# A change to a kernel

A Trainium2 kernel in raw Bass. Each change is traced through the code before it is run; then its result is given, and at the end why.

## The inputs

From the reference program:

~~~python
kernel_name = 'mk_seq_postln_d2_jaxref_r8_f1d74d'
~~~

The reference program's inputs, by name, type and shape:

~~~text
L0_attn_hidden_states: float32 [2, 2048, 128]
L0_attn_conv_w: float32 [128, 4]
L0_attn_Wq: float32 [128, 64]
L0_attn_Wk: float32 [128, 64]
L0_attn_Wv: float32 [128, 128]
L0_attn_Wb: float32 [128, 4]
L0_attn_Wg: float32 [128, 128]
L0_attn_norm_w: float32 [32]
L0_attn_Wo: float32 [128, 128]
L0_ffn_gate_w: float32 [128, 8]
L0_ffn_w1: float32 [8, 128, 512]
L0_ffn_b1: float32 [8, 512]
L0_ffn_w2: float32 [8, 512, 128]
L0_ffn_b2: float32 [8, 128]
L1_attn_wq_w: float32 [128, 128]
L1_attn_wq_b: float32 [128]
L1_attn_wk_w: float32 [128, 128]
L1_attn_wk_b: float32 [128]
L1_attn_wv_w: float32 [128, 128]
L1_attn_wv_b: float32 [128]
L1_attn_wo_w: float32 [128, 128]
L1_attn_wo_b: float32 [128]
L1_ffn_Wr: float32 [128, 8]
L1_ffn_br: float32 [8]
L1_ffn_W1: float32 [8, 128, 256]
L1_ffn_W3: float32 [8, 128, 256]
L1_ffn_W2: float32 [8, 256, 128]
~~~

## The kernel

This version passes the check below. Parts that the changes do not touch are left out, as marked.

~~~python
from contextlib import ExitStack
import concourse.bass as bass
from concourse import mybir
F32 = mybir.dt.float32
U32 = mybir.dt.uint32
I32 = mybir.dt.int32
ALU = mybir.AluOpType
ACT = mybir.ActivationFunctionType
AX = mybir.AxisListType
P = 128
B, L, D = 2, 2048, 128
BLOCKS = B * L // P
PER = BLOCKS // B
H, DK, DV = 4, 16, 32
QK = H * DK
CH = 32
SUB = 16
NC = P // CH
KC = 3
WID = 2 * QK + 2 * D + H
RW = DV + DK
E = 8
EPS = 1e-5
def spread(ap, n):
    return ap.unsqueeze(len(ap.shape)).broadcast_to([*ap.shape, n])
# ... lines 26 to 41 left out
GROUPS = B * PER // 4
QKW = 2 * QK
MAGIC = 1597463007.0
def blocks_of(g):
    n = (g % B) * PER + 4 * (g // B)
    return slice(n, n + 4)
# ... lines 48 to 50 left out
    at = (g % B) * L + (g // B) * 512
# ... lines 52 to 69 left out
    to, of = halves(now.rearrange("p (b h) c -> p b h c", b=B)), halves(all_steps)
# ... lines 71 to 74 left out
def stage_project(nc, io, sb):
    with ExitStack() as st:
        def tmp(name, shp):
            return st.enter_context(nc.sbuf_tensor(name, shp, F32))
        def sem(name):
            return take(nc, name)
        def bank(name, shp):
            return st.enter_context(nc.psum_tensor(name, shp, F32))
        x, vk, kq, kqT, gk, gateT, mb, ident = (sb[n] for n in ("r", "vk", "kq", "kqT", "gk", "gateT", "mb", "ident"))
        mask_s, eye, ones_h = sb["mask_s"], sb["eye"], sb["ones_h"]
        xT = tmp("xT", [D, B, KC + L])
# ... lines 86 to 99 left out
        wT, b_q, b_k, b_v, b_o, tri, of_j, of_jd, b_qj, S = (sb["l_" + n] for n in (
            "wT", "b_q", "b_k", "b_v", "b_o", "tri", "of_j", "of_jd", "b_qj", "S"))
        n = H * SUB * SUB
        A, T = (sb["spare"][:, i * n:(i + 1) * n].rearrange("p (i h j) -> p i h j", h=H, j=SUB) for i in range(2))
        prod, w_raw = sb["spare"][:, 2 * n:2 * n + H * 64], sb["spare"][:, 3 * n:3 * n + 4 * D].rearrange("p (i d) -> p i d", d=D)
        vk_now, kq_now, gk_now, tinv = sb["vk_now"], sb["kq_now"], sb["gk_now"], sb["tinv"]
        l_in, l_const, l_masks, l_ps = sem("l_in"), sem("l_const"), sem("l_masks"), sem("l_ps")
        a_in, t_set, i_step, t_stored, back, now_in = (sem(n) for n in ("a_in", "t_set", "i_step", "t_stored", "back", "now_in"))
# ... lines 108 to 408 left out
NH, LC = 16, 64
DH = D // NH
HALF = PER // 2 * P
def half_of(dram, b, u):
    at = b * L + u * HALF
# ... lines 414 to 416 left out
def clear_inverse(pool, T, done):
    flat = T[:, :, :, :].rearrange("p j h i -> p (j h i)")
# ... lines 419 to 434 left out
def stage_delta(nc, io, sb, a_stored, first_back, router, router_in, o_in, gated, squared):
    with ExitStack() as st:
        def tmp(name, shp):
            return st.enter_context(nc.sbuf_tensor(name, shp, F32))
        def sem(name):
            return take(nc, name)
        def bank(name, shp):
            return st.enter_context(nc.psum_tensor(name, shp, F32))
        vk, kq, kqT, gk, mb, tinv, oT = (sb[n] for n in ("vk", "kq", "kqT", "gk", "mb", "tinv", "oT"))
# ... lines 444 to 448 left out
        on = [tmp(f"on{i}", [P, NC, B, 2 * CH]) for i in range(2)]
        mt, qe = tmp("mt", [P, NC, B, CH]), tmp("qe", [P, B, NC, CH])
        S = tmp("S", [P, NC, B, DV])
        psY = bank("d_psY", [P, 2, 512])
        psC, psS, psO = bank("d_psC", [P, NC, 512]), bank("d_psS", [P, B, DV]), bank("d_psO", [P, B, P])
        vk_in, kq_in, gk_in, y_ps, y_sb, z_ps, z_sb, w_ps, uw_done, c_ps, on_done, qe_done, s_ps, s_sb, o_ps, const = (
            sem(n) for n in ("vk_in", "kq_in", "gk_in", "y_ps", "y_sb", "z_ps", "z_sb", "w_ps", "uw_done", "c_ps", "on_done",
                             "qe_done", "s_ps", "s_sb", "o_ps", "d_const"))
        passed, ones_set = sem("passed"), sem("ones_set")
# ... lines 458 to 460 left out
        a_in, t_set, i_step, t_stored, back = (sem(n) for n in ("j_a_in", "j_t_set", "j_step", "j_t_stored", "j_back"))
# ... lines 462 to 480 left out
        with nc.Block() as block:
# ... lines 482 to 517 left out
            def _(pool):
                pool.wait_ge(first_back, 16 * B)
                for t in range(PER):
                    if t == PER // 2:
                        pool.wait_ge(back, 16 * B)
                    for i, used in ((0, y_ps), (1, w_ps)):
                        if t:
                            pool.wait_ge(used, t)
                        for b in range(B):
                            n = t + b * PER
                            ins = pool.tensor_tensor(tb[i][:, b], tinv[:, n].rearrange("p (h i) -> p h i", h=H).unsqueeze(2).broadcast_to([P, H, 2, SUB]),
# ... lines 529 to 559 left out
            def _(pe):
# ... lines 561 to 573 left out
                def across(t, start):
# ... lines 575 to 578 left out
                    for bh in IN_TURN:
                        for c in range(NC):
                            at = key(place(c, bh % H))
# ... lines 582 to 588 left out
                def per_chunk(t, b):
# ... lines 590 to 592 left out
                    for h in range(H):
                        bh, at = b * H + h, seat(b * H + h)
# ... lines 595 to 598 left out
                    for h in range(H):
                        bh, at = b * H + h, seat(b * H + h)
# ... lines 601 to 604 left out
                    for h in range(H):
                        bh, at = b * H + h, seat(b * H + h)
# ... lines 607 to 710 left out
def stage_close_delta(nc, io, sb, w, v, router, w_in, v_in, gated, squared):
    with ExitStack() as st:
        def tmp(name, shp):
            return st.enter_context(nc.sbuf_tensor(name, shp, F32))
        def sem(name):
            return take(nc, name)
        def bank(name, shp):
            return st.enter_context(nc.psum_tensor(name, shp, F32))
        oT, gateT, r, ident, x = (sb[n] for n in ("oT", "gateT", "r", "ident", "x"))
        wo, nw, pick, lift, eps, logits = (sb[n] for n in ("wo", "nw", "pick", "lift", "eps", "logits"))
        wn = tmp("c_wn", [H * DV, D])
        xs = [tmp(f"c_xs{i}", [P, 512]) for i in range(2)]
        rs = tmp("c_rs", [P, GROUPS // 2, P])
        stats = tmp("c_stats", [P, GROUPS, 4, 6])
        mean, gap, m2, ve, sd, rstd, shift = (tmp(f"c_{n}", [P, GROUPS, 4]) for n in ("mean", "gap", "m2", "ve", "sd", "rstd", "shift"))
        psB, psO, psT = ([bank(f"c_ps{n}{i}", [P, 512]) for i in range(2)] for n in ("B", "O", "T"))
        psL, psM = bank("c_psL", [P, B, PER, E]), bank("c_psM", [P, GROUPS // 2, P])
        m_ps, m_root, m_inv, b_ps, scaled, o_ps, r_done, wn_done = (sem(f"c_{n}") for n in (
            "m_ps", "m_root", "m_inv", "b_ps", "scaled", "o_ps", "r_done", "wn_done"))
        s_step, ve_done, rooted, stat_done, n_done, t_ps, t_sb, l_ps = (sem(f"c_{n}") for n in (
# ... lines 731 to 736 left out
        with nc.Block() as block:
# ... lines 738 to 753 left out
            def _(act):
# ... lines 755 to 764 left out
                def normalise(g):
                    act.wait_ge(stat_done, [i for i, (lo, hi) in enumerate(SETS) if lo <= g < hi][0] + 1)
                    for k in range(4):
                        n = blocks_of(g).start + k
                        ins = act.activation(x[:, n], r[:, n], ACT.Identity, scale=rstd[:, g, k:k + 1], bias=shift[:, g, k:k + 1])
# ... lines 770 to 848 left out
            def _(dve):
# ... lines 850 to 853 left out
                def scale(g):
# ... lines 855 to 861 left out
                def tally(g):
                    dve.wait_ge(r_done, g + 1)
                    for k in range(4):
                        ins = nc.vector.bn_stats(stats[:, g, k], r[:, blocks_of(g).start + k])
# ... lines 866 to 921 left out
TILES = (B * L + E * (P - 1)) // P
def stage_single(nc, io, sb, tag, w_in, wa, wb, b2):
    F = io["L0_ffn_w1"].shape[2]
    NF = F // P
    PACK = 8
# ... lines 927 to 929 left out
    with ExitStack() as st:
        def tmp(name, shp, dt=F32):
            return st.enter_context(nc.sbuf_tensor(f"{tag}_{name}", shp, dt))
        def sem(name):
            return take(nc, f"{tag}_{name}")
        def bank(name, shp):
            return st.enter_context(nc.psum_tensor(f"{tag}_{name}", shp, F32))
        lg, xe, ident, slot_of = sb["logits"], sb["xe"], sb["ident"], sb["slot"]
# ... lines 938 to 940 left out
        before, ones = tmp("before", [P, P], F16), tmp("ones", [P, P], F16)
        tri = tmp("tri", [BLOCKS, BLOCKS + 1])
# ... lines 943 to 954 left out
        xT = [tmp(f"xT{i}", [D, P]) for i in range(2)]
# ... lines 956 to 959 left out
        stats, mv = tmp("stats", [P, TILES, 6]), tmp("mv", [P, TILES, 2])
# ... lines 961 to 963 left out
        psX, psR, psC = bank("psX", [P, 512]), bank("psR", [P, 512]), bank("psC", [P, 512])
        const, step, exped, weighed, selected, counted, upto_done, placed, split, hot, hot_col, found, decoded, numbered, packed, read, stored = (sem(n) for n in (
            "const", "step", "exped", "weighed", "selected", "counted", "upto_done", "placed", "split", "hot", "hot_col", "found", "decoded", "numbered", "packed",
            "read", "stored"))
        b1_in, b1_ps, b1_done, y_done, var, spread_of, rooted = (sem(n) for n in ("b1_in", "b1_ps", "b1_done", "y_done", "var", "spread_of", "rooted"))
        up_in = [sem(f"up_in{i}") for i in range(WDEEP)]
        row_in = [sem(f"row_in{i}") for i in range(ROWS)]
        x_ps, x_sb, h_ps, h_done, y_ps, z_done, n_done, sent = (sem(n) for n in (
            "x_ps", "x_sb", "h_ps", "h_done", "y_ps", "z_done", "n_done", "sent"))
        x_dram, outs = io["xe_dram"], io["outs0"].rearrange("(n p) d -> p n d", p=P)
        def every(ap, n):
            return ap.unsqueeze(1).broadcast_to([ap.shape[0], n, ap.shape[1]])
        def expert(eng, g):
            at = eng.value_load(words[0:1, g // PACK:g // PACK + 1], min_val=0, max_val=2 ** 24 - 1) if g % PACK == 0 else expert.word[eng]
            expert.word[eng] = at
            return (at >> (3 * (g % PACK))) & (E - 1)
        expert.word = {}
        ps_place = psH[0][:, 0:2].rearrange("p k l -> p (k l)")
        ps_count, ps_total, ps_words, ps_found = psX[0:BLOCKS, 0:E], psC[:, 0:E], psR[0:1, 256:256 + WORDS], psR[:, 0:TILES]
        with nc.Block() as block:
# ... lines 984 to 989 stand in the diff
                sp.wait_ge(w_in, 16 * 3)
                sp.wait_ge(read, 1)
                for g in range(TILES + LAG):
# ... lines 993 to 997 left out
                    if g >= LAG:
                        sp.wait_ge(n_done, g - LAG + 1)
                        sp.dma_start(outs[:, g - LAG], z[:, g - LAG]).then_inc(sent, 16)
# ... lines 1001 to 1006 stand in the diff
                pool.iota(col_no[:, :], pattern=[[1, TILES]], base=0, channel_multiplier=0, allow_small_or_imprecise_dtypes=True)
                pool.iota(pos_no[:, :], pattern=[[1, P]], base=0, channel_multiplier=0, allow_small_or_imprecise_dtypes=True)
                pool.iota(code[:, :], pattern=[[P, BLOCKS]], base=-B * L // 2, channel_multiplier=1, allow_small_or_imprecise_dtypes=True)
# ... lines 1010 to 1014 left out
                pool.memset(tri[:, :], 1.0)
                pool.memset(xe[:, :, D + 1:XW], 0.0)
# ... lines 1017 to 1020 left out
                pool.affine_select(out=tri[:, :], in_=tri[:, :], compare_op=ALU.is_ge, fill=0.0, base=-1, pattern=[[1, BLOCKS + 1]],
# ... lines 1022 to 1026 left out
                for vw in sb["l_vw"]:
                    pool.memset(vw[:, :, :, :], 0.0)
                pool.wait_ge(split, 2)
                for c in range(BLOCKS // CUT):
                    n = slice(c * CUT, c * CUT + CUT)
                    pool.tensor_tensor(at_col[:, n], is_col[:, n], spread(code[:, n], TILES), ALU.mult).then_inc(hot_col, 1)
                pool.wait_ge(decoded, 1)
                pool.wait_ge(stored, 16)
                def gather(g):
                    if g >= LEAD:
                        pool.wait_ge(x_ps, g - LEAD + 1)
                    if g >= ROWS:
                        pool.wait_ge(z_done, g - ROWS + 1)
                    pool.indirect_dma_start(out=row[g % ROWS][:, :], out_offset=None, in_=x_dram,
                                            in_offset=bass.IndirectOffsetOnAxis(ap=read_at[:, g:g + 1], axis=0)).then_inc(row_in[g % ROWS], 16)
                def root(g):
                    pool.wait_ge(var, g + 1)
                    pool.tensor_scalar(ve[:, g:g + 1], mv[:, g, 1:2], EPS, None, ALU.add).then_inc(spread_of, 1)
                    pool.wait_ge(spread_of, g + 1)
                    pool.tensor_tensor(rs[:, g:g + 1], ve[:, g:g + 1], power[:, :], ALU.pow).then_inc(rooted, 1)
                for g in range(TILES + ROWS):
                    if g < TILES:
                        gather(g)
                    if g >= ROWS:
                        root(g - ROWS)
                for i in range(ROWS):
                    pool.wait_ge(row_in[i], 16 * ((TILES - 1 - i) // ROWS + 1))
            @block.tensor
            def _(pe):
                pe.wait_ge(b1_in, 16)
                nc.tensor.transpose(psY[0][:, 0:E * NF], b1_rows[:, :], ident[0:E * NF, 0:E * NF]).then_inc(b1_ps, 1)
                pe.wait_ge(const, 2 + PACK)
                pe.wait_ge(selected, 1)
                for e in range(E):
                    mm = nc.tensor.matmul(ps_count[:, e:e + 1], sel[:, :, e], ones[:, 0:1], start=True, stop=True)
                mm.then_inc(counted, 1)
# ... lines 1063 to 1075 left out
                def x_up(g):
# ... lines 1077 to 1079 left out
                    nc.tensor.transpose(psX[:, 0:P], row[g % ROWS][:, 0:D], ident[:, :]).then_inc(x_ps, 1)
                def up(g):
# ... lines 1082 to 1085 left out
                    for f in range(NF):
                        mm = nc.tensor.matmul(psH[g % 3][:, f], up_w[g % WDEEP][:, f * P:(f + 1) * P], xT[g % 2][:, :], start=True, stop=True)
                    mm.then_inc(h_ps, 1)
                def down(g, who):
# ... lines 1090 to 1095 left out
                    mm.then_inc(y_ps, 1)
# ... lines 1097 to 1109 left out
            def _(act):
# ... lines 1111 to 1113 left out
                act.activation(b1[:, :], psY[0][:, 0:E * NF], ACT.Copy).then_inc(b1_done, 1)
# ... lines 1115 to 1135 left out
            def _(dve):
# ... lines 1137 to 1149 left out
                v.tensor_tensor(sel[:, :, :], every(rank[:, :], BLOCKS), spread(key[:, :], E), ALU.is_equal).then_inc(selected, 1)
                dve.wait_ge(exped, 2)
                link(v.tensor_reduce(den[:, :], ex[:, :, :], AX.X, ALU.add))
                v.reciprocal(xe[:, :, D], den[:, :]).then_inc(weighed, 1)
                dve.wait_ge(counted, 1)
                v.tensor_tensor(upto[:, :, :], every(ps_count, BLOCKS + 1), spread(tri[:, :], E), ALU.mult).then_inc(upto_done, 1)
# ... lines 1156 to 1170 left out
                v.tensor_tensor(is_col[:, :, :], every(col_no[:, :], BLOCKS), spread(col_h[:, :], TILES), ALU.is_equal).then_inc(split, 1)
                for c in range(BLOCKS // CUT):
                    n = slice(c * CUT, c * CUT + CUT)
                    v.tensor_tensor(at_pos[:, n], every(pos_no[:, :], CUT), spread(pos_h[:, n], P), ALU.is_equal).then_inc(hot, 1)
# ... lines 1175 to 1182 left out
                def add(g):
                    who, rw = expert(dve, g), row[g % ROWS]
                    dve.wait_ge(y_ps, g + 1)
                    if g:
                        dve.wait_ge(z_done, g)
                    v.tensor_tensor(y[:, :], psY[g % 2][:, 0:D], b2[:, bass.ds(who, 1)].rearrange("p a d -> p (a d)"), ALU.add).then_inc(y_done, 1)
                    dve.wait_ge(y_done, g + 1)
                    v.scalar_tensor_tensor(z[:, g], y[:, :], rw[:, D:D + 1], rw[:, 0:D], ALU.mult, ALU.add).then_inc(z_done, 1)
                    dve.wait_ge(z_done, g + 1)
                    link(v.bn_stats(stats[:, g], z[:, g]))
                    v.bn_aggr(mv[:, g], stats[:, g]).then_inc(var, 1)
                def normalise(g):
                    dve.wait_ge(rooted, g + 1)
                    v.tensor_scalar(z[:, g], z[:, g], mv[:, g, 0:1], rs[:, g:g + 1], ALU.subtract, ALU.mult).then_inc(n_done, 1)
# ... lines 1197 to 1201 left out
                    if g >= 2:
                        normalise(g - 2)
def stage_attend(nc, io, sb, router, br_in):
# ... lines 1205 to 1210 stand in the diff
            return st.enter_context(nc.sbuf_tensor(f"l_{name}", shp, F32))
        def sem(name):
            return take(nc, f"l_{name}")
# ... lines 1214 to 1222 stand in the diff
        kT = [tmp(f"kT{i}", [D, 4, P]) for i in range(2)]
        kt = [tmp(f"kt{i}", [P, 4, D]) for i in range(2)]
        A = [t.rearrange("p (r k j l) -> p r k j l", r=R, k=2, j=NJ) for t in rooms[2:4]]
# ... lines 1226 to 1242 stand in the diff
            at = g // B % 2
            if c == 0:
                return S[:, g % B, 1 - at, 3, 1]
            return S[:, g % B, at, (c - 1) // 2, (c - 1) % 2]
        def half(ch):
            return slice(ch * C, (ch + 1) * C)
        def quad(r):
            return slice(32 * r, 32 * r + 32)
        with nc.Block() as block:
            @block.sync
            def _(sp):
                sp.dma_start(sb["br1"][:, :], io["L1_ffn_br"].rearrange("(a e) -> a e", a=1).broadcast_to([P, E])).then_inc(br_in, 16)
                sp.wait_ge(br_in, 16)
            @block.gpsimd
            def _(pool):
                def gather(g):
                    for n in range(blocks_of(g).start, blocks_of(g).stop):
                        pool.indirect_dma_start(out=xe[:, n, 0:D], out_offset=None, in_=io["outs0"],
                                                in_offset=bass.IndirectOffsetOnAxis(ap=slot[:, n:n + 1], axis=0)).then_inc(row_in[g], 16)
                def add_bias(g):
# ... lines 1263 to 1268 stand in the diff
                        add_bias(g - 2)
                add_bias(G - 2)
# ... lines 1271 to 1276 stand in the diff
                        pe.wait_ge(v_sb, g)
                    for k in range(4):
                        mm = nc.tensor.transpose(psR[0][:, k], xe[:, blocks_of(g).start + k, 0:D], ident[:, :])
                    mm.then_inc(x_ps, 1)
                def queries(g):
                    pe.wait_ge(x_sb, g + 1)
                    nc.tensor.matmul(flat(psR[0][:, :, :]), wT[:, 0], flat(xT[:, :, :]), start=True, stop=True).then_inc(q_ps, 1)
                def keys(g):
                    pe.wait_ge(q_half, g + 1)
                    nc.tensor.matmul(flat(psR[0][:, :, :]), wT[:, 1], flat(xT[:, :, :]), start=True, stop=True).then_inc(k_ps, 1)
                def turn_keys(g):
                    pe.wait_ge(k_sb, g + 1)
                    if g >= 2:
                        pe.wait_ge(z_done, g - 1)
                    elif g:
                        pe.wait_ge(d_sb, g)
                    for k in range(4):
                        mm = nc.tensor.transpose(psR[1][:, k], kT[g % 2][:, k], ident[:, :])
                    mm.then_inc(kt_ps, 1)
# ... lines 1296 to 1302 stand in the diff
                    if pair == 0:
                        pe.wait_ge(q_half, g + 1)
                        pe.wait_ge(k_sb, g + 1)
                    if n:
                        pe.wait_ge(a_sb, R * n)
                    for k in range(2):
                        for r in range(R):
                            for ch in range(2):
                                c = 4 * pair + 2 * k + ch
                                mm = nc.tensor.matmul(psA[r][half(ch), k], kT[g % 2][quad(r), 2 * pair + k, half(ch)],
                                                      qm[g % 2][quad(r), c].rearrange("p j l -> p (j l)"), start=True, stop=True)
                            if k:
                                mm.then_inc(a_ps, 1)
                def deltas(g):
                    pe.wait_ge(kt_sb, g + 1)
                    pe.wait_ge(v_sb, g + 1)
                    for k in range(4):
                        for n, rows in enumerate((half(0), slice(0, P))):
                            for r in range(R):
                                mm = nc.tensor.matmul(psR[1][quad(r), k, 32 * n:32 * n + 32], kt[g % 2][rows, k, quad(r)],
                                                      vw[g % 2][rows, k, 1 + NJ * r:1 + NJ * r + NJ, 0:DH], start=True, stop=True)
                    mm.then_inc(d_ps, 1)
                def attend(g, k):
                    pair = k // 2
                    if k == 0 and g:
                        pe.wait_ge(o_sb, g)
                    pe.wait_ge(s_sb, 4 * g + k + 1)
                    for ch in range(2):
                        for r in range(R):
                            nc.tensor.matmul(psO[quad(r), ch, half(k)], state_of(g, 2 * k + ch)[quad(r)], qT[g % 3][quad(r), 2 * k + ch],
                                             start=(k == 0), stop=False, skip_group_check=True)
                    if k % 2 == 0:
                        pe.wait_ge(a_sb, UNITS * g + R * pair + R)
                    for j in range(NJ):
                        for r in range(R):
                            for ch in range(2):
                                at = 4 * DH * (1 + NJ * r + j) - DH * j
                                mm = nc.tensor.matmul(psO[quad(r), ch, half(k)],
                                                      vw[g % 2][half(ch), k].rearrange("p h c -> p (h c)")[:, at:at + 4 * DH],
                                                      A[pair][half(ch), r, k % 2, j], start=False, stop=(j == NJ - 1), skip_group_check=True)
                    if k % 2:
                        mm.then_inc(o_ps, 1)
# ... lines 1345 to 1374 stand in the diff
                        turn_x(g + 1)
                    if back:
                        attend(g - 1, 2)
                    if ahead:
                        queries(g + 1)
                    if now:
                        deltas(g)
                    if back:
# ... lines 1383 to 1397 stand in the diff
                    if ahead:
                        values(g + 1)
                        turn_keys(g + 1)
            @block.scalar
            def _(act):
                def copy_x(g):
                    act.wait_ge(x_ps, g + 1)
                    act.activation(flat(xT[:, :, :]), flat(psR[0][:, :, :]), ACT.Copy).then_inc(x_sb, 1)
                def copy_q(g):
                    act.wait_ge(q_ps, g + 1)
                    if g >= 3:
                        act.wait_ge(o_ps, 2 * (g - 2))
                    act.activation(qT[g % 3][:, :, :].rearrange("p c l -> p (c l)"), flat(psR[0][:, :, :]), ACT.Identity, bias=b_q[:, 0:1])
                    if g >= 2:
                        act.wait_ge(a_ps, UNITS * (g - 1))
                    for j in range(NJ):
                        ins = act.activation(qm[g % 2][:, :, j], psR[0][:, :, :].rearrange("p k (c l) -> p (k c) l", l=C), ACT.Identity,
                                             scale=of_j[:, j:j + 1], bias=b_qj[:, j:j + 1])
                    ins.then_inc(q_half, 1)
                def copy_k(g):
                    act.wait_ge(k_ps, g + 1)
                    act.activation(flat(kT[g % 2][:, :, :]), flat(psR[0][:, :, :]), ACT.Identity, bias=b_k[:, 0:1]).then_inc(k_sb, 1)
                def copy_kt(g):
                    act.wait_ge(kt_ps, g + 1)
                    act.activation(flat(kt[g % 2][:, :, :]), flat(psR[1][:, :, :]), ACT.Copy).then_inc(kt_sb, 1)
                def copy_out(g):
                    act.wait_ge(o_ps, 2 * g + 2)
                    act.activation(oT[:, :, :, :].rearrange("p k c l -> p c k l"), psO[:, :, 0:4 * C].rearrange("p c (k l) -> p c k l", k=4),
                                   ACT.Copy).then_inc(o_sb, 1)
                def root(g):
                    act.wait_ge(var, g + 1)
                    act.activation(sd[:, :], ve[:, :], ACT.Sqrt).then_inc(rooted, 1)
                def normalise(g):
# ... lines 1431 to 1440 stand in the diff
                copy_kt(0)
                for g in range(G + 2):
                    if g + 1 < G:
                        copy_x(g + 1)
                    if g >= 2:
                        normalise(g - 2)
                    if g + 1 < G:
# ... lines 1448 to 1455 stand in the diff
                    if 1 <= g <= G:
                        root(g - 1)
            @block.vector
            def _(dve):
                v = nc.vector
                def mask_scores(g, pair):
                    n = R * (2 * g + pair)
                    if g:
                        dve.wait_ge(o_ps, 2 * g + pair - 1)
                    for r in range(R):
                        dve.wait_ge(a_ps, n + r + 1)
                        v.tensor_tensor(A[pair][:, r].rearrange("p k j l -> p (k j) l"), psA[r][:, :, :].rearrange("p k (j l) -> p (k j) l", l=C),
                                        tri[:, :].unsqueeze(1).broadcast_to([P, 2 * NJ, C]), ALU.mult).then_inc(a_sb, 1)
                def keep_deltas(g):
                    dve.wait_ge(d_ps, g + 1)
                    if g:
                        dve.wait_ge(s_sb, 4 * g)
                    v.tensor_tensor(dS[:, :, :, :], psR[1][:, :, 0:2 * NJ * DH].rearrange("p k (n e) -> p k n e", n=2),
                                    of_jd[:, :].unsqueeze(1).unsqueeze(1).broadcast_to([P, 4, 2, NJ * DH]), ALU.mult).then_inc(d_sb, 1)
                def add_states(g):
                    for k in range(4):
                        if k:
                            dve.wait_ge(s_sb, 4 * g + k)
                        else:
                            dve.wait_ge(d_sb, g + 1)
                        v.tensor_tensor(S[:, g % B, g // B % 2, k], dS[:, k], state_of(g, 2 * k).unsqueeze(1).broadcast_to([P, 2, NJ * DH]),
# ... lines 1482 to 1499 stand in the diff
                        ins = v.bn_aggr(mv[:, k], stats[:, k])
                    ins.then_inc(stat, 1)
                    dve.wait_ge(stat, 2 * g + 2)
                    v.tensor_scalar(ve[:, :], mv[:, :, 1], EPS, None, ALU.add).then_inc(var, 1)
                def invert_root(g):
                    dve.wait_ge(rooted, g + 1)
# ... lines 1506 to 1514 stand in the diff
                    if far:
                        invert_root(g - 2)
                    if now:
                        mask_scores(g, 0)
# ... lines 1519 to 1526 stand in the diff
                        copy_v(g + 1)
                    if 1 <= g <= G:
                        statistics(g - 1)
def stage_chain(nc, io, sb, tag, v_in, br_in, wac, wb):
# ... lines 1531 to 1540 left out
    with ExitStack() as st:
        def tmp(name, shp, dt=F32):
            return st.enter_context(nc.sbuf_tensor(f"{tag}_{name}", shp, dt))
        def sem(name):
            return take(nc, f"{tag}_{name}")
        def sems(name, n=2):
            return [sem(f"{name}{i}") for i in range(n)]
        def bank(name, shp):
            return st.enter_context(nc.psum_tensor(f"{tag}_{name}", shp, F32))
        lg, xe, ident = sb["logits"], sb["xe"], sb["ident"]
# ... lines 1551 to 1560 left out
        before, ones = tmp("before", [P, P], F16), tmp("ones", [P, P], F16)
        tri = tmp("tri", [BLOCKS, BLOCKS + 1])
# ... lines 1563 to 1570 left out
        met, some, nth = tmp("met", [P, E, PAIRS]), tmp("some", [P, E]), tmp("nth", [P, E])
# ... lines 1572 to 1575 left out
        xT = sb["spare"][:, 0:B * L + P].rearrange("p (t l) -> p t l", l=P)
        pre, hT = [tmp(f"pre{i}", [P, NF, P]) for i in range(2)], [tmp(f"hT{i}", [P, NF, P]) for i in range(DEEP)]
        up_w = [tmp(f"up_w{i}", [D, 2 * F]) for i in range(WDEEP)]
        stats, mv = tmp("stats", [P, BLOCKS, 6]), tmp("mv", [P, BLOCKS, 2])
        power, ve, rs, shift = tmp("power", [P, 1]), *(tmp(n, [P, BLOCKS]) for n in ("ve", "rs", "shift"))
        psH = [bank(f"psH{i}", [P, UPS, P]) for i in range(3)]
        psY = [bank(f"psY{i}", [P, 512]) for i in range(3)]
        psX, psR = bank("psX", [P, 512]), bank("psR", [P, 512])
        const, step, exped, owned, recip, g_step, weighed, stored = (sem(n) for n in (
# ... lines 1585 to 1588 left out
        x_ps, x_sb, h_ps, silu, h_done, y_ps, z_done, var, rooted, shifted, n_done, sent = (sem(n) for n in (
# ... lines 1590 to 1608 left out
        with nc.Block() as block:
# ... lines 1610 to 1625 left out
            def _(pool):
                pool.iota(rank[:, :], pattern=[[-1, E]], base=E, channel_multiplier=0, allow_small_or_imprecise_dtypes=True)
                at = 0
# ... lines 1629 to 1652 left out
                held, at = holds[:, :, :].rearrange("p e q -> p (e q)"), 0
# ... lines 1654 to 1693 left out
                at = 0
# ... lines 1695 to 1792 left out
            def _(dve):
# ... lines 1794 to 1832 left out
                for i in range(2):
                    n = slice(i * BLOCKS // 2, (i + 1) * BLOCKS // 2)
                    ins = v.tensor_tensor(picked[:, n], every(first[:, :], BLOCKS // 2), halves_of[i], ALU.add)
# ... lines 1836 to 1868 left out
                def add(i, at, t):
                    z = row[:, bass.ds(t, 1)][:, 0, 0:D]
                    dve.wait_ge(y_ps, i + 1)
                    if i:
                        dve.wait_ge(z_done, i)
                    v.scalar_tensor_tensor(z, psY[i % 3][:, 0:D], flat_row[:, bass.ds(t * XW + at + D, 1)], z, ALU.mult, ALU.add).then_inc(z_done, 1)
                def statistics(t):
                    dve.wait_ge(z_done, done_by(t))
                    link(v.bn_stats(stats[:, t], row[:, t, 0:D]))
                    v.bn_aggr(mv[:, t], stats[:, t]).then_inc(var, 1)
# ... lines 1879 to 1893 left out
def build(nc, io):
# ... lines 1895 to 1897 left out
    with ExitStack() as ctx:
        def keep(name, shp):
            return ctx.enter_context(nc.sbuf_tensor(name, shp, F32))
        sb = {"ident": keep("ident", [P, P]), "r": keep("r", [P, BLOCKS, D])}
# ... lines 1902 to 1904 left out
        for n, shp in (("wT", [D, 4, D]), ("b_q", [D, 1]), ("b_k", [D, 1]), ("b_v", [P, D]), ("b_o", [P, D]), ("tri", [P, LC]), ("of_j", [P, 4]),
                       ("of_jd", [P, 4 * DH]), ("b_qj", [P, 4]), ("S", [P, B, 2, 4, 2, 4 * DH])):
            sb["l_" + n] = keep("l_" + n, shp)
        sb["oT"], sb["gateT"] = sb["spare"][:, 0:B * L].rearrange("p (b l) -> p b l", b=B), sb["spare"][:, B * L:2 * B * L]
# ... lines 1909 to 1911 left out
        router = [keep(f"router{i}", [D, E]) for i in range(2)]
        with ExitStack() as steps:
            def step(name, shp):
                return steps.enter_context(nc.sbuf_tensor(name, shp, F32))
# ... lines 1916 to 1922 left out
            stage_delta(nc, io, sb, *made, router, router_in, o_in, gated, squared)
# ... lines 1924 to 1926 left out
        sb["xe"], sb["logits"] = keep("xe", [P, BLOCKS, XW]), keep("logits", [P, BLOCKS, E])
        sb["x"], sb["br1"] = sb["xe"][:, :, 0:D], keep("br1", [P, E])
        sb["slot"] = ctx.enter_context(nc.sbuf_tensor("slot", [P, BLOCKS], U32))
        w_in, v_in = (take(nc, n) for n in ("m_w_in", "m_v_in"))
# ... lines 1931 to 1936 stand in the diff
            br_in = take(nc, "br_in")
            stage_attend(nc, io, sb, router[1], br_in)
        give_back(nc, (v_in, br_in))
# ... lines 1940 to 1945 left out
    arrays, io = {}, {}
# ... lines 1947 to 1950 left out
        io[short] = nc.dram_tensor(f"in_{name}", a.shape, mybir.dt.from_np(a.dtype), kind="ExternalInput").ap()
# ... lines 1952 to 1955 left out
~~~

## The check

Each version is built for the chip and then run in the instruction-level simulator with its race detector on. The run must end, and the outputs must be finite and agree with the reference within bounds. A version can fail by a data race, a semaphore race, a deadlock, NaN or inf, wrong values, a read of memory that it has not written, or a refusal by the build. The simulator fills memory that was never written with NaN and refuses most reads of bytes that still belong to an earlier tile.

## Change 1, to the kernel above

~~~diff
--- before.py
+++ after.py
@@ -984,6 +984,7 @@
             @block.sync
             def _(sp):
                 sp.dma_start(b1_rows[:, :], io["L0_ffn_b1"].rearrange("e (f p) -> (e f) p", p=P)).then_inc(b1_in, 16)
+                sp.dma_start(sb["l_wo_raw"][:, :], io["L1_wo_w"][:, :]).then_inc(b1_in, 16)
                 sp.wait_ge(weighed, 1)
                 sp.wait_ge(const, 2)
                 sp.dma_start(x_dram.rearrange("(n p) c -> p n c", p=P), xe[:, :, :]).then_inc(stored, 16)
@@ -1001,6 +1002,7 @@
                 for i in range(WDEEP):
                     sp.wait_ge(up_in[i], 16 * ((TILES - 1 - i) // WDEEP + 1))
                 sp.wait_ge(sent, 16 * TILES)
+                sp.wait_ge(b1_in, 32)
             @block.gpsimd
             def _(pool):
                 pool.iota(rank[:, :], pattern=[[-1, E]], base=E, channel_multiplier=0, allow_small_or_imprecise_dtypes=True)
@@ -1205,6 +1207,9 @@
     C, R = LC, 4
     NJ = NH // R
     UNITS = 2 * R
+    DE = D + E
+    def flat(ap):
+        return ap.rearrange("p a d -> p (a d)")
     G = GROUPS
     with ExitStack() as st:
         def tmp(name, shp):
@@ -1214,9 +1219,9 @@
         def bank(name, shp):
             return st.enter_context(nc.psum_tensor(f"l_{name}", shp, F32))
         xe, ident, slot, logits = sb["xe"], sb["ident"], sb["slot"], sb["logits"]
-        wT, b_q, b_k, b_v, b_o, tri, of_j, of_jd, b_qj, vw, S = (sb["l_" + n] for n in (
-            "wT", "b_q", "b_k", "b_v", "b_o", "tri", "of_j", "of_jd", "b_qj", "vw", "S"))
-        xT, xs, z, oT = tmp("xT", [D, 4, P]), tmp("xs", [D, 4, P]), tmp("z", [P, 4, D]), tmp("oT", [D, 4, 2, C])
+        wT, b_q, b_k, b_v, b_o, tri, of_j, of_jd, b_qj, vw, S, wo_raw = (sb["l_" + n] for n in (
+            "wT", "b_q", "b_k", "b_v", "b_o", "tri", "of_j", "of_jd", "b_qj", "vw", "S", "wo_raw"))
+        xT, z, oT = tmp("xT", [D, 4, P]), tmp("z", [P, 4, DE]), tmp("oT", [D, 4, 2, C])
         qT = [tmp(f"qT{i}", [D, 8, C]) for i in range(3)]
         rooms = [sb["spare"][:, i * 4 * 512:(i + 1) * 4 * 512] for i in range(4)]
         qm = [t.rearrange("p (c j l) -> p c j l", c=8, j=NJ) for t in rooms[0:2]]
@@ -1226,17 +1231,20 @@
         dS = tmp("dS", [P, 4, 2, NJ * DH])
         stats, mv, ve, sd, rstd, shift = (tmp(n, shp) for n, shp in (("stats", [P, 4, 6]), ("mv", [P, 4, 2]), ("ve", [P, 4]), ("sd", [P, 4]),
                                                                      ("rstd", [P, 4]), ("shift", [P, 4])))
+        ones_d, rc, b_oT, b_r = tmp("ones_d", [P, P]), tmp("rc", [D, E]), tmp("b_oT", [D, P]), tmp("b_r", [P, E])
+        wv_r, wo_r, zl = tmp("wv_r", [D, DE]), tmp("wo_r", [D, DE]), tmp("zl", [P, 4, E])
         psA = [bank(f"psA{r}", [P, 2, NJ * C]) for r in range(R)]
         psO = bank("psO", [P, 2, 512])
         psR = [bank(f"psR{i}", [P, 4, P]) for i in range(2)]
+        wide_v, wide_y = (flat(psR[i][:, :, :])[:, 0:3 * DE].rearrange("p (k d) -> p k d", k=3) for i in range(2))
+        last_v, last_y = (psO[:, i, 4 * C:4 * C + DE] for i in range(2))
+        ones_set, mean_ps, rc_done, prep_ps, v_wide, prepared = (sem(n) for n in ("ones_set", "mean_ps", "rc_done", "prep_ps", "v_wide", "prepared"))
         row_in = [sem(f"row_in{g}") for g in range(G)]
         x_ps, x_sb, xb_done, q_ps, k_ps, k_sb, kt_ps, kt_sb, v_ps, v_sb = (sem(n) for n in (
             "x_ps", "x_sb", "xb_done", "q_ps", "k_ps", "k_sb", "kt_ps", "kt_sb", "v_ps", "v_sb"))
-        a_ps, a_sb, d_ps, d_sb, s_sb, q_half, o_ps, o_sb, y_ps, z_done, stat, var, rooted, inv, shifted, xn_done, t_ps, t_sb, l_ps, l_sb = (sem(n) for n in (
+        a_ps, a_sb, d_ps, d_sb, s_sb, q_half, o_ps, o_sb, y_ps, z_done, stat, var, rooted, inv, shifted, xn_done, l_sb = (sem(n) for n in (
             "a_ps", "a_sb", "d_ps", "d_sb", "s_sb", "q_half", "o_ps", "o_sb", "y_ps", "z_done", "stat", "var", "rooted", "inv", "shifted", "xn_done",
-            "t_ps", "t_sb", "l_ps", "l_sb"))
-        def flat(ap):
-            return ap.rearrange("p a d -> p (a d)")
+            "l_sb"))
         def xe_of(g):
             return xe[:, blocks_of(g), 0:D]
         def state_of(g, c):
@@ -1263,6 +1271,7 @@
                     pool.wait_ge(row_in[g], 64)
                     pool.wait_ge(x_ps, g + 1)
                     pool.tensor_tensor(xe_of(g), xe_of(g), b_o[:, :].unsqueeze(1).broadcast_to([P, 4, D]), ALU.add).then_inc(xb_done, 1)
+                pool.memset(ones_d[:, :], 1.0 / D).then_inc(ones_set, 1)
                 for g in range(G):
                     gather(g)
                     if g >= 2:
@@ -1271,6 +1280,13 @@
                 add_bias(G - 1)
             @block.tensor
             def _(pe):
+                def prepare():
+                    pe.wait_ge(ones_set, 1)
+                    nc.tensor.matmul(psA[0][:, 0, 0:E], ones_d[:, :], router[:, :], start=True, stop=True).then_inc(mean_ps, 1)
+                    nc.tensor.transpose(psA[1][:, 0, 0:P], b_o[:, :], ident[:, :]).then_inc(mean_ps, 1)
+                    pe.wait_ge(rc_done, 2)
+                    nc.tensor.matmul(psA[2][:, 0, 0:E], wo_raw[:, :], rc[:, :], start=True, stop=True)
+                    nc.tensor.matmul(psA[3][:, 0, 0:E], b_oT[:, :], rc[:, :], start=True, stop=True).then_inc(prep_ps, 1)
                 def turn_x(g):
                     pe.wait_ge(row_in[g], 64)
                     if g:
@@ -1296,7 +1312,7 @@
                 def values(g):
                     pe.wait_ge(k_sb, g + 1)
                     for k in range(4):
-                        mm = nc.tensor.matmul(psR[0][:, k], xT[:, k], wT[:, 2], start=True, stop=True)
+                        mm = nc.tensor.matmul(wide_v[:, k] if k < 3 else last_v, xT[:, k], wv_r[:, :], start=True, stop=True)
                     mm.then_inc(v_ps, 1)
                 def scores(g, pair):
                     n = 2 * g + pair
@@ -1345,30 +1361,19 @@
                 def output(g):
                     pe.wait_ge(o_sb, g + 1)
                     pe.wait_ge(d_sb, min(g + 2, G))
-                    if g:
-                        pe.wait_ge(l_sb, g)
                     for k in range(4):
-                        mm = nc.tensor.matmul(psR[1][:, k], oT[:, k].rearrange("p c l -> p (c l)"), wT[:, 3], start=True, stop=True)
+                        mm = nc.tensor.matmul(wide_y[:, k] if k < 3 else last_y, oT[:, k].rearrange("p c l -> p (c l)"), wo_r[:, :], start=True, stop=True)
                     mm.then_inc(y_ps, 1)
-                def turn_normed(g):
-                    pe.wait_ge(xn_done, 4 * g + 4)
-                    pe.wait_ge(z_done, g + 1)
-                    pe.wait_ge(d_sb, min(g + 3, G))
-                    for k in range(4):
-                        mm = nc.tensor.transpose(psR[1][:, k], xe[:, blocks_of(g).start + k, 0:D], ident[:, :])
-                    mm.then_inc(t_ps, 1)
-                def route(g):
-                    pe.wait_ge(t_sb, g + 1)
-                    for k in range(4):
-                        mm = nc.tensor.matmul(psR[1][:, k, 0:E], xs[:, k], router[:, :], start=True, stop=True)
-                    mm.then_inc(l_ps, 1)
+                prepare()
                 turn_x(0)
                 queries(0)
                 keys(0)
                 turn_keys(0)
+                pe.wait_ge(prepared, 1)
+                pe.wait_ge(v_wide, 1)
                 values(0)
-                for g in range(G + 2):
-                    now, ahead, back, far = g < G, g + 1 < G, 1 <= g <= G, g >= 2
+                for g in range(G + 1):
+                    now, ahead, back = g < G, g + 1 < G, 1 <= g <= G
                     if now:
                         scores(g, 0)
                     if ahead:
@@ -1383,15 +1388,10 @@
                         attend(g - 1, 3)
                     if now:
                         scores(g, 1)
-                    if far:
-                        turn_normed(g - 2)
                     if ahead:
                         keys(g + 1)
                     if now:
                         attend(g, 0)
-                    if far:
-                        route(g - 2)
-                    if now:
                         attend(g, 1)
                     if back:
                         output(g - 1)
@@ -1431,10 +1431,9 @@
                     act.wait_ge(shifted, g + 1)
                     act.wait_ge(xb_done, g + 1)
                     for k in range(4):
-                        act.activation(xe[:, blocks_of(g).start + k, 0:D], z[:, k], ACT.Identity, scale=rstd[:, k:k + 1], bias=shift[:, k:k + 1]).then_inc(xn_done, 1)
-                def copy_normed(g):
-                    act.wait_ge(t_ps, g + 1)
-                    act.activation(flat(xs[:, :, :]), flat(psR[1][:, :, :]), ACT.Copy).then_inc(t_sb, 1)
+                        act.activation(xe[:, blocks_of(g).start + k, 0:D], z[:, k, 0:D], ACT.Identity, scale=rstd[:, k:k + 1], bias=shift[:, k:k + 1]).then_inc(xn_done, 1)
+                act.activation(wv_r[:, 0:D], wT[:, 2], ACT.Copy)
+                act.activation(wo_r[:, 0:D], wT[:, 3], ACT.Copy).then_inc(v_wide, 1)
                 copy_x(0)
                 copy_q(0)
                 copy_k(0)
@@ -1448,8 +1447,6 @@
                         copy_q(g + 1)
                     if 1 <= g <= G:
                         copy_out(g - 1)
-                    if g >= 2:
-                        copy_normed(g - 2)
                     if g + 1 < G:
                         copy_k(g + 1)
                         copy_kt(g + 1)
@@ -1482,18 +1479,26 @@
                                         ALU.add).then_inc(s_sb, 1)
                 def copy_v(g):
                     dve.wait_ge(v_ps, g + 1)
-                    v.tensor_tensor(vw[g % 2][:, :, 1:NH + 1, 0:DH], psR[0][:, :, :].rearrange("p k (h d) -> p k h d", d=DH),
-                                    b_v[:, :].rearrange("p (h d) -> p h d", d=DH).unsqueeze(1).broadcast_to([P, 4, NH, DH]), ALU.add).then_inc(v_sb, 1)
+                    by_head, at = b_v[:, :].rearrange("p (h d) -> p h d", d=DH), blocks_of(g).start
+                    v.tensor_tensor(vw[g % 2][:, 0:3, 1:NH + 1, 0:DH], wide_v[:, :, 0:D].rearrange("p k (h d) -> p k h d", d=DH),
+                                    by_head.unsqueeze(1).broadcast_to([P, 3, NH, DH]), ALU.add)
+                    v.tensor_tensor(vw[g % 2][:, 3, 1:NH + 1, 0:DH], last_v[:, 0:D].rearrange("p (h d) -> p h d", d=DH), by_head, ALU.add)
+                    v.tensor_tensor(xe[:, at:at + 3, D:DE], wide_v[:, :, D:DE], b_r[:, :].unsqueeze(1).broadcast_to([P, 3, E]), ALU.add)
+                    v.tensor_tensor(xe[:, at + 3, D:DE], last_v[:, D:DE], b_r[:, :], ALU.add).then_inc(v_sb, 1)
                 def residual(g):
                     dve.wait_ge(y_ps, g + 1)
                     dve.wait_ge(xb_done, g + 1)
                     if g:
                         dve.wait_ge(xn_done, 4 * g)
-                    v.tensor_tensor(z[:, :, :], xe_of(g), psR[1][:, :, :], ALU.add).then_inc(z_done, 1)
+                    if g:
+                        dve.wait_ge(l_sb, g)
+                    at = blocks_of(g).start
+                    v.tensor_tensor(z[:, 0:3], xe[:, at:at + 3, 0:DE], wide_y, ALU.add)
+                    v.tensor_tensor(z[:, 3], xe[:, at + 3, 0:DE], last_y, ALU.add).then_inc(z_done, 1)
                 def statistics(g):
                     dve.wait_ge(z_done, g + 1)
                     for k in range(4):
-                        ins = v.bn_stats(stats[:, k], z[:, k])
+                        ins = v.bn_stats(stats[:, k], z[:, k, 0:D])
                     ins.then_inc(stat, 1)
                     dve.wait_ge(stat, 2 * g + 1)
                     for k in range(4):
@@ -1506,9 +1511,15 @@
                     v.reciprocal(rstd[:, :], sd[:, :]).then_inc(inv, 1)
                     dve.wait_ge(inv, g + 1)
                     v.scalar_tensor_tensor(shift[:, :], mv[:, :, 0], -1.0, rstd[:, :], ALU.mult, ALU.mult).then_inc(shifted, 1)
-                def copy_logits(g):
-                    dve.wait_ge(l_ps, g + 1)
-                    v.tensor_copy(logits[:, blocks_of(g)], psR[1][:, :, 0:E]).then_inc(l_sb, 1)
+                    v.tensor_tensor(logits[:, blocks_of(g)], z[:, :, D:DE], spread(rstd[:, :], E), ALU.mult).then_inc(l_sb, 1)
+                dve.wait_ge(mean_ps, 2)
+                v.tensor_tensor(rc[:, :], router[:, :], psA[0][:, 0, 0:E], ALU.subtract).then_inc(rc_done, 1)
+                v.tensor_copy(b_oT[:, :], psA[1][:, 0, 0:P]).then_inc(rc_done, 1)
+                dve.wait_ge(rc_done, 1)
+                v.tensor_copy(wv_r[:, D:DE], rc[:, :])
+                dve.wait_ge(prep_ps, 1)
+                v.tensor_copy(wo_r[:, D:DE], psA[2][:, 0, 0:E])
+                v.tensor_copy(b_r[:, :], psA[3][:, 0, 0:E]).then_inc(prepared, 1)
                 copy_v(0)
                 for g in range(G + 2):
                     now, far = g < G, g >= 2
@@ -1519,8 +1530,6 @@
                         keep_deltas(g)
                         add_states(g)
                         mask_scores(g, 1)
-                    if far:
-                        copy_logits(g - 2)
                     if 1 <= g <= G:
                         residual(g - 1)
                     if g + 1 < G:
@@ -1931,6 +1940,7 @@
         stage_close_delta(nc, io, sb, w, v, router, w_in, v_in, gated, squared)
         give_back(nc, (w_in, v_in))
         with ExitStack() as att:
+            sb["l_wo_raw"] = att.enter_context(nc.sbuf_tensor("l_wo_raw", [D, D], F32))
             sb["l_vw"] = [att.enter_context(nc.sbuf_tensor(f"l_vw{i}", [P, 4, NH + 1, 4 * DH], F32)) for i in range(2)]
             stage_single(nc, io, sb, "e0", w_in, **w)
             give_back(nc, (v_in,))
~~~

### Trace

**Step 1. The hunks in order.**
- `stage_single` sync: a second load, `sb["l_wo_raw"]`, also `then_inc(b1_in, 16)`; at the end of the block `sp.wait_ge(b1_in, 32)`.
- `stage_attend` setup: `DE = D + E = 136`; `xs` goes, `z` widens to [P, 4, 136]; new `ones_d`, `rc`, `b_oT`, `b_r`, `wv_r`, `wo_r`, `zl`. `wide_v`/`wide_y` view three 136-wide slots of `psR[0]`/`psR[1]`; `last_v`/`last_y` are columns 256:392 of `psO[:, 0]`/`psO[:, 1]`. Semaphores `ones_set`, `mean_ps`, `rc_done`, `prep_ps`, `v_wide`, `prepared` come; `t_ps`, `t_sb`, `l_ps` go.
- gpsimd: memset of `ones_d`.
- PE: `prepare()`; `values` and `output` widened; `turn_normed` and `route` removed, and the `l_sb` wait in `output`; the loop shrinks to G + 1.
- ACT: two copies into `wv_r`, `wo_r`; `copy_normed` removed.
- DVE: `copy_v`, `residual` split in two parts; `logits` computed in `invert_root`; setup of `rc` and the folded weights.
- `build`: allocates `l_wo_raw`.

**Step 2. Shapes and space.** 3 × 136 = 408 fp32, within the 512 of one `psR` bank. `last_*` ends at 256 + 136 = 392 ≤ 512. The added SBUF is a few KiB per partition against 2 KiB freed, and the total cannot be formed from the printed lines. `XW` is not printed, so whether `xe[..., D:DE]` fits in a row cannot be read; nothing is concluded.

**Step 3. Algebra.** `ones_d.T @ router` gives the column means and `rc = router - mean`. `wo_raw.T @ rc` is the output weight times `rc`, if `wT[:, 3]` is the transpose of `wo_raw`. `x @ rc + b_r + o @ wo_r` is then the centred logit, and `rstd` scales it. The mean term falls out because the columns of `rc` sum to zero. The values are right.

**Step 4. Preparation order.** PE waits `ones_set` 1 and raises `mean_ps` to 2. DVE waits 2, writes `rc` and `b_oT`, and `rc_done` reaches 2. PE waits 2 and raises `prep_ps`. DVE fills `wo_r` and `b_r`, then raises `prepared`, which PE awaits before `values(0)`. ACT raises `v_wide` on the second copy of its FIFO queue. `psA` is next written by `scores(0, 0)`, after `prepared`. No cycle appears.

**Step 5. Does the start flag of `last_v` damage an open sum in `psO`?** `values(g+1)` comes after `attend(g, 1)` and before `attend(g, 2)`. Its `start=True` clears the bits of bank 0 and leaves the data. `attend(g, 2)` has `start=False` on columns 128:192, whose bits are already clear, so its first matmul overwrites and the rest add. The sums of k = 0 and 1 are complete. `output(g-1)` does the same to bank 1 at an equally harmless place.

**Step 6. Can PE write a `psO` bank while DVE reads its `last_*` columns?** `copy_v(g+1)` reads bank 0. In a middle trip (g + 1 = 3), `turn_x(4)` waits `v_sb` ≥ 4, which includes `copy_v(3)`, before `attend(2, 2)`. For bank 1, `turn_keys(g+1)` waits `z_done` ≥ g, which covers `residual(g-1)`. Both hold for middle trips.

**Step 7. The last trips, G = 8.** `turn_x` and `turn_keys` run only under `ahead`. At g = 7, PE issues `scores(7, 0)` and then `attend(6, 2)`. The waits there are `q_half`, `k_sb`, `a_sb` ≥ 56 and `s_sb` ≥ 27, all met before DVE reaches `copy_v(7)`, which follows `mask_scores(6, 1)` and `residual(5)`. The `v_sb` ≥ 8 wait stands in `deltas(7)`, after `attend(6, 2)`. So `attend(6, 2)` writes bank 0 with nothing ordering it against the read of `last_v`.

At g = 8, `attend(7, 2)` directly follows `output(6)`, needing `s_sb` ≥ 31 and `a_sb` ≥ 64, both raised before `residual(6)`. `residual(6)` can only begin once `output(6)` raises `y_ps`, and it reads bank 1 while `attend(7, 2)` writes it. The columns differ, but the Trainium skill's PSUM page says that TensorE and VectorE on one bank and quadrant collide even at disjoint columns. This is a finding of a bank conflict.

**Step 8. The shared `b1_in`.** The sync queue now issues two loads back to back:
`sp.dma_start(b1_rows...).then_inc(b1_in, 16)`
`sp.dma_start(sb["l_wo_raw"]...).then_inc(b1_in, 16)`
with no wait between. PE still has `pe.wait_ge(b1_in, 16)` and then transposes `b1_rows`. Can the second load supply part of the 16? The skill's DMA page says each DMA posts its increments engine by engine, that completion is not FIFO per issuing queue, and that two DMAs in flight on one semaphore let the first threshold pass early. With HWDGE, a load on k < 16 engines even posts 16 − k at once. So 16 can be reached by a mixture, say 8 from each, while rows of `b1_rows` are missing.

**Step 9. Does another line close it?** No wait stands between that wait and the transpose. `sp.wait_ge(b1_in, 32)` is at the end of the sync program and protects the later reader of `wo_raw`, not this transpose. ACT waiting on `b1_ps` would inherit the early transpose. The suspicion stands: different increments can meet this wait.

**Step 10. Remaining places.** `residual` waits `l_sb` ≥ g, so the `z` logit columns are read before they are overwritten; `normalise` is covered by `xn_done` ≥ 4g. `logits` reads `rstd` after the `inv` wait. The removed wait of `turn_normed` on `xn_done` goes with its own read of `xe`. `zl` is never used.

**Step 11. Weighing.** There are two faults. The `b1_in` wait is ambiguous on every schedule and is met at the first PE instruction of `stage_single`. The `psO` conflict comes only in the last trips of the later `stage_attend`. The semaphore race is expected to be reported first, with a data race as the alternative label.

Verdict before the run: it fails with a semaphore race (chance of passing: 8 in 100).

### Result

The version failed with a semaphore race.

~~~text
SemaphoreRace: PE (I-4764) waits for semaphore $117 e0_b1_in >= 16, which can be met by SP (I-3766) (incremented it to 16) and also by SP (I-3767) (incremented it to 32): on hardware the wait may pass after either.
~~~

## Trying a fix

Step 8 found this: PE's wait `e0_b1_in >= 16` can pass on SP's I-3766, the `b1_rows` load, or on I-3767, the `l_wo_raw` load. The second load must follow the counted 16. Step 7's bank conflict in `attend` is mended as well.

~~~diff
--- before.py
+++ after.py
@@ -985,4 +985,5 @@
             def _(sp):
                 sp.dma_start(b1_rows[:, :], io["L0_ffn_b1"].rearrange("e (f p) -> (e f) p", p=P)).then_inc(b1_in, 16)
+                sp.wait_ge(b1_in, 16)
                 sp.dma_start(sb["l_wo_raw"][:, :], io["L1_wo_w"][:, :]).then_inc(b1_in, 16)
                 sp.wait_ge(weighed, 1)
@@ -1343,4 +1344,8 @@
                     if k == 0 and g:
                         pe.wait_ge(o_sb, g)
+                    if k == 2:
+                        pe.wait_ge(v_sb, min(g + 2, G))
+                        if g:
+                            pe.wait_ge(z_done, g)
                     pe.wait_ge(s_sb, 4 * g + k + 1)
                     for ch in range(2):
~~~

SP now issues the second load only after the first has raised `b1_in` to 16, so its increment follows those that PE counts. In `attend(g, 2)`, the new waits cover `copy_v(g + 1)` and `residual(g - 1)`, whose matmuls PE issued in earlier trips, so no cycle is seen. The remaining risk is in `stage_attend`, never reached past this message: the start flags inside `psO`, the columns `D:DE` of `xe`, and the rounding of the folded logits. Chance of passing: 80 in 100.

The patched version passed the check.

The pass confirms that holding I-3767 back until the first 16 has arrived removes the ambiguity; the version was not run on a chip. It cures the fault and gives up the overlap of the two loads. The `psO` waits were in the same run and never tested alone, so that hunk is not proven. In the middle trips they repeat what `turn_x` and `turn_keys` already wait for.

## Why change 1 failed

The deciding rule is in the Trainium skill's DMA page: completion is not FIFO per issuing engine, and two DMAs in flight on one semaphore let increments of the later fill the count of the earlier. An increment that the wait did not count is harmless once it is ordered after the wait, or after the increments that the wait counted. Before the change only the first load is printed as raising `b1_in`, so the full count meant that it had landed. A chip could be harmed too: by the same page the transpose could read stale `b1_rows`. The harm itself was not run.

The trace in hindsight. Steps 8 and 9 decided it, and the message bears them out. Step 3 assumed that `wT[:, 3]` is the transpose of `wo_raw`, and step 9 that ACT waits on `b1_ps`; both rest on left-out lines. The passing run supports the first within the check's bounds. Step 7 named a second fault, the `psO` conflict in the last trips. Recounted with G = 8, its thresholds 56, 27, 64 and 31 hold. The patched version orders the two reads it named: at k = 2, `attend(6, 2)` waits for `v_sb` ≥ 8 and `attend(7, 2)` for `z_done` ≥ 7. The conflict by itself was not run, since the first failure came earlier and the patch mended both places at once.

To carry over. When a second DMA is added on a semaphore that already has a waiter, check that every wait on it asks for the full sum of the loads that can be in flight, or that the second load is issued only after the first count has arrived; a full-sum wait on another engine, later, does not protect the first reader.
